# A change to a kernel

A Trainium2 kernel in raw Bass. Each change is traced through the code before it is run; then its result is given, and at the end why.

## The inputs

From the reference program:

~~~python
kernel_name = 'mk_flamingo_gated_d4_seqx_r4_a23e6f'
~~~

The reference program's inputs, by name, type and shape:

~~~text
x: float32 [8, 256, 256]
ctx_1024: float32 [8, 256, 256]
mask_BxS2_bf1: bool [8, 256]
g_xattn: float32 [4]
g_ffn: float32 [4]
L0_ffn_w_gate: float32 [704, 256]
L0_ffn_w_up: float32 [704, 256]
L0_ffn_w_down: float32 [256, 704]
L1_xattn_Wq: float32 [256, 1024]
L1_xattn_Wk: float32 [256, 1024]
L1_xattn_Wv: float32 [256, 1024]
L1_xattn_Wo: float32 [1024, 256]
L1_xattn_bo: float32 [256]
L1_ffn_gate_W: float32 [8, 256]
L1_ffn_w1_e: float32 [8, 256, 1024]
L1_ffn_w3_e: float32 [8, 256, 1024]
L1_ffn_w2_e: float32 [8, 1024, 256]
L1_ffn_w1_s: float32 [8, 256, 128]
L1_ffn_w3_s: float32 [8, 256, 128]
L1_ffn_w2_s: float32 [8, 128, 256]
L2_xattn_W_out: float32 [256, 256]
L2_xattn_b_out: float32 [256]
L2_ffn_w_gate: float32 [768, 256]
L2_ffn_w_up: float32 [768, 256]
L2_ffn_w_down: float32 [256, 768]
L3_ffn_w_gate: float32 [1024, 256]
L3_ffn_w_up: float32 [1024, 256]
L3_ffn_w_down: float32 [256, 1024]
~~~

## The kernel

This version passes the check below. Parts that the changes do not touch are left out, as marked.

~~~python
from contextlib import ExitStack
import concourse.bass as bass
from concourse import mybir
P = 128
F32 = mybir.dt.float32
F32R = mybir.dt.float32r
BF16 = mybir.dt.bfloat16
U32 = mybir.dt.uint32
I32 = mybir.dt.int32
I16 = mybir.dt.int16
U16 = mybir.dt.uint16
U8 = mybir.dt.uint8
# ... lines 13 to 15 left out
B, S, D = 8, 256, 256
TILES = B * S // P
KD = D // P
LN_EPS = 1e-5
# ... lines 20 to 22 left out
class Chain:
    def __init__(self, sem, per):
        self.sem, self.per = sem, per
    def turn(self, eng, n):
        self.eng, self.n, self.j = eng, n, 0
        return self
    def link(self, ins):
        ins.then_inc(self.sem, 1)
        self.j += 1
        assert self.j <= self.per
        self.eng.wait_ge(self.sem, self.n * self.per + self.j)
# ... lines 34 to 36 left out
    def sb(self, name, shape, dt=F32):
        return self.ctx.enter_context(self.nc.sbuf_tensor(name, shape, dt))
    def sem(self, name):
        return self.ctx.enter_context(self.nc.semaphore(name))
# ... lines 41 to 59 left out
    def sb(self, name, shape, dt=F32):
        return self.ctx.enter_context(self.nc.sbuf_tensor(f"{self.name}_{name}", shape, dt))
    def ps(self, name, shape, dt=F32):
        return self.ctx.enter_context(self.nc.psum_tensor(f"{self.name}_{name}", shape, dt))
    def sem(self, name):
        self.sems.append(self.nc.alloc_semaphore(f"{self.name}_{name}"))
        return self.sems[-1]
# ... lines 67 to 83 left out
        for lag, step in steps:
# ... lines 85 to 100 left out
class Norm:
    def __init__(self, core, st, slots=2):
        self.core, self.nc, self.slots = core, core.nc, slots
        self.stats = st.sb("ln_stats", [P, slots, 6])
        self.mv = st.sb("ln_mean_var", [P, slots, 2])
        self.rstd = st.sb("ln_rstd", [P, slots])
# ... lines 107 to 135 left out
    def gpsimd_rstd_two(self, pool, t):
# ... lines 137 to 141 left out
        nc.gpsimd.tensor_tensor(self.rstd[:, s:s + 2], self.rstd[:, s:s + 2],
                                self.core.minus_half[:, :].broadcast_to([P, 2]), ALU.pow).then_inc(self.rstd_ready, 2)
# ... lines 144 to 147 left out
    def vector_apply(self, dve, t, par):
        dve.wait_ge(self.rstd_ready, t + 1)
        self.nc.vector.tensor_scalar(self.core.xn[:, t, :], self.core.x[:, t, :], self.mv[:, par, 0:1],
                                     self.rstd[:, par:par + 1], ALU.subtract, ALU.mult).then_inc(self.done, 1)
# ... lines 152 to 159 left out
        self.ps = [st.ps(f"{name}{k}", [P, 512]) for k in range(n)]
# ... lines 161 to 192 left out
        before = [b + c for b, c in zip(self.base, self.count)]
# ... lines 194 to 198 left out
class KeysValues:
    PER = 8
    ALL = B * PER
    RING = 4
# ... lines 203 to 208 left out
        core.c_list = nc.dram_tensor("turned_context", [B, P, KD, S], F32, kind="Internal").ap()
        self.c_list = core.c_list
        st = Stage(nc, ctx, "kv")
# ... lines 212 to 215 left out
        self.mask8, self.bias = st.sb("mask8", [P, B * S], U8), st.sb("bias", [P, D])
# ... lines 217 to 221 left out
        self.last = {}
# ... lines 223 to 225 left out
    def load_small(self, sp):
        sp.dma_start(self.mask8[:, :], self.ins["mask_BxS2_bf1"].rearrange("b s -> (b s)").partition_broadcast(P)
                     ).then_inc(self.small_in, 16)
        sp.dma_start(self.bias[:, :], self.ins["L1_xattn_bo"].partition_broadcast(P)).then_inc(self.small_in, 16)
# ... lines 230 to 236 left out
        self.last[bank] = u
# ... lines 238 to 250 left out
    def keep(self, act, u, ps):
# ... lines 252 to 264 left out
        self.nc.scalar.activation(dst, ps[:, :], ACT.Copy).then_inc(self.kept, 1)
# ... lines 266 to 282 left out
def stage_fast_attention(nc, core, ins):
    TEMP = 32.0
    kv = core.kv
    tg = core.tg[:, 0:1]
    with ExitStack() as ctx:
        first = Norm(core, Stage(nc, ctx, "load"), 4)
        st = Stage(nc, ctx, "fa")
# ... lines 290 to 295 left out
        total, rtot = st.sb("total", [P, 2, KD]), st.sb("rtot", [P, 2, KD])
# ... lines 297 to 367 left out
        def _(act):
# ... lines 369 to 371 left out
            nc.scalar.activation(core.tg[:, :], graw[:, :], ACT.Tanh).then_inc(tanh_done, 1)
            nc.scalar.preload_act_table(ACT.Exp)
            def copy(b):
                act.wait_ge(vt_ps, b + 1)
                nc.scalar.activation(kv.cT[:, b, :, :], ps_t[:, b % 2, :, :], ACT.Copy).then_inc(kv.cT_ready, 1)
            def exponent(b):
# ... lines 378 to 380 left out
                for ct in range(KD):
                    nc.scalar.activation(attn[:, b % 2, ct, :], ps_s[:, b % 2, ct, :], ACT.Exp, scale=1.0 / TEMP,
                                         bias=nb[:, b % 2, ct:ct + 1],
                                         accum_out=total[:, b % 2, ct:ct + 1]).then_inc(exp_done, 1)
# ... lines 385 to 394 left out
        def _(pool):
            nc.gpsimd.memset(core.minus_half[:, :], -0.5).then_inc(const_a, 1)
            nc.gpsimd.memset(core.eps[:, :], LN_EPS)
            nc.gpsimd.memset(core.ident[:, :], 0.0).then_inc(const_a, 1)
# ... lines 399 to 413 left out
        def _(dve):
# ... lines 415 to 430 left out
            def divide(b):
                par = b % 2
                dve.wait_ge(exp_done, KD * (b + 1))
                nc.vector.reciprocal(rtot[:, par, :], total[:, par, :]).then_inc(recip, 1)
# ... lines 435 to 465 left out
class Fp4:
# ... lines 467 to 469 left out
    def __init__(self, nc, st, name, width, once=False):
        self.nc, self.width, self.nb = nc, width, width // self.BLOCK
        nb = self.nb
        self.amax, self.scale = st.sb(f"{name}_amax", [P, nb]), st.sb(f"{name}_scale", [P, nb])
# ... lines 474 to 480 left out
        self.step = st.sem(f"{name}_step")
# ... lines 482 to 484 left out
    def wide(self, ap):
# ... lines 486 to 493 left out
    def invert(self, dve, n):
        dve.wait_ge(self.step, n * self.STEPS + 2)
        self.nc.vector.reciprocal(self.rscale[:, :], self.scale[:, :]).then_inc(self.step, 1)
# ... lines 497 to 512 left out
    def round_up(self, dve, n):
        dve.wait_ge(self.step, n * self.STEPS + 7)
        self.nc.vector.scalar_tensor_tensor(self.up[:, :], self.above[:, :], self.HALF_MAGIC, self.a[:, :],
                                            ALU.add, ALU.add).then_inc(self.step, 1)
    def round_down(self, dve, n):
        dve.wait_ge(self.step, n * self.STEPS + 8)
        self.nc.vector.scalar_tensor_tensor(self.down[:, :], self.above[:, :], self.HALF_MAGIC, self.up[:, :],
                                            ALU.add, ALU.subtract).then_inc(self.step, 1)
# ... lines 521 to 530 left out
        st = Stage(nc, ctx, "f4n")
# ... lines 532 to 548 left out
def stage_fp4_ffn(nc, core, ins):
    tg = core.tg[:, 4:5]
# ... lines 551 to 555 left out
    with ExitStack() as outer:
# ... lines 557 to 559 left out
        offset = sto.sb("offset", [P, 1])
        quant_x, xq = Fp4(nc, sto, "q", D), sto.sb("xq", [P, 2, D])
        with ExitStack() as ctx:
# ... lines 563 to 567 left out
            ps = st.ps("ps", [P, 2, 4 * P])
# ... lines 569 to 637 left out
            def _(pool):
                nc.gpsimd.memset(offset[:, :], -Fp4.HALF_MAGIC).then_inc(offset_ready, 1)
# ... lines 640 to 663 left out
            def _(act):
# ... lines 665 to 667 left out
                def copy(g0, g1):
                    for g in range(g0, g1):
                        blocks, out = parts[g]
                        act.wait_ge(filled, g + 1)
                        nc.scalar.activation(out, ps[:, g % 2, 0:len(blocks) * P], ACT.Copy).then_inc(copied, 1)
# ... lines 673 to 687 left out
        with ExitStack() as ctx:
# ... lines 689 to 691 left out
            xT = st.sb("xT", [P, 2, KD, P])
# ... lines 693 to 695 left out
            ps_x = st.ps("ps_x", [P, 512])
# ... lines 697 to 702 left out
            x_ps, xT_ready = st.sem("x_ps"), st.sem("xT_ready")
# ... lines 704 to 720 left out
            def _(pe):
# ... lines 722 to 724 left out
                def turn_x(t, par):
                    pe.wait_ge(quant.ready, t + 1)
                    if not isinstance(t, int) or t >= 1:
                        pe.wait_ge(xT_ready, t)
# ... lines 729 to 731 left out
                    last.then_inc(x_ps, 1)
                def gate_up(t, par):
                    pe.wait_ge(xT_ready, t + 1)
# ... lines 735 to 781 left out
            def _(act):
                def copy_x(t, par):
                    act.wait_ge(x_ps, t + 1)
                    if later(t):
                        act.wait_ge(gu_ps, 2 * (t - 1))
                    nc.scalar.activation(xT[:, par, :, :].rearrange("p k n -> p (k n)"), ps_x[:, 0:D], ACT.Copy
                                         ).then_inc(xT_ready, 1)
# ... lines 789 to 794 left out
                def copy_h(t, par):
                    for c in range(2):
# ... lines 797 to 799 left out
                        nc.scalar.activation(hT[:, par, 3 * c:3 * c + 3, :].rearrange("p k n -> p (k n)"),
                                             ps_h[:, 0:3 * P], ACT.Copy).then_inc(hT_ready, 1)
# ... lines 802 to 892 left out
def stage_cross_attention(nc, core, ins):
# ... lines 894 to 898 left out
    tg = core.tg[:, 1:2]
    kv = core.kv
    with ExitStack() as ctx:
        st = Stage(nc, ctx, "ca")
# ... lines 903 to 905 left out
        bias, mask8 = kv.bias, kv.mask8
        mask_add = st.sb("mask_add", [P, B, S], BF16)
        xT = st.sb("xT", [P, KD, S])
# ... lines 909 to 1038 left out
        def _(act):
            wm, wt = Walk(main, act), Walk(turned, act)
            def fill(b, kind, n):
# ... lines 1042 to 1052 left out
                else:
                    nc.scalar.activation(qT[:, b % 2, 2 * n:2 * n + 2, :].rearrange("p k s -> p (k s)"), ps[:, :],
                                         ACT.Copy, scale=SCALE).then_inc(empty, 1)
            ahead = {}
            def exponent(g, e_):
                wm.when_read(ahead[g, e_])
                for it in range(2):
                    n = 2 * e_ + it
                    nc.scalar.activation(e[:, g % 3, e_, it, :], scored[:, g % 2, e_, it, :], ACT.Exp, scale=-1.0,
                                         bias=neg_max[:, g % 2, n:n + 1], accum_out=sums[:, g % 2, n:n + 1]
# ... lines 1063 to 1083 left out
        def _(dve):
            wm, wt = Walk(main, dve), Walk(turned, dve)
            dve.wait_ge(kv.small_in, 32)
            nc.vector.tensor_scalar(mask_add[:, :, :].rearrange("p b s -> p (b s)"), mask8[:, :], -1.0, -NEG,
                                    ALU.add, ALU.mult).then_inc(mask_ready, 1)
            dve.wait_ge(mask_ready, 1)
            nc.vector.tensor_scalar(bias[:, :], bias[:, :], tg, None, ALU.mult).then_inc(bias_ready, 1)
# ... lines 1091 to 1145 left out
        def _(pool):
            pool.wait_ge(bias_ready, 1)
            with pool.Fori(0, TILES) as t:
                nc.gpsimd.tensor_tensor(core.x[:, t, :], core.x[:, t, :], bias[:, :], ALU.add).then_inc(bias_added, 1)
# ... lines 1150 to 1152 left out
        st = Stage(nc, ctx, "nw")
        int_ff, bit_ff = ins["L2_ffn_w_gate"].shape[0], ins["L3_ffn_w_gate"].shape[0]
        self.int_wT, self.int_wdT = st.sb("int_wT", [P, 2, KD, int_ff]), st.sb("int_wdT", [P, int_ff // P, D])
# ... lines 1156 to 1160 left out
class LocalParts:
    DH, RT = 16, 4
    def __init__(self, nc, core, ins, ctx):
        self.nc, self.ins, self.core = nc, ins, core
        st = Stage(nc, ctx, "lp")
        self.const, self.loaded = core.next_weights.local_const, core.next_weights.local_in
        self.wo, self.bias = st.sb("wo", [P, KD, D]), st.sb("bias", [P, D])
# ... lines 1168 to 1171 left out
    def load(self, sp):
        sp.dma_start(self.wo[:, :, :], self.ins["L2_xattn_W_out"].rearrange("(r p) k -> p r k", p=P)
                     ).then_inc(self.loaded, 16)
        sp.dma_start(self.bias[:, :], self.ins["L2_xattn_b_out"].partition_broadcast(P)).then_inc(self.loaded, 16)
    def gpsimd_constants(self, pool):
# ... lines 1177 to 1199 left out
        nc.gpsimd.tensor_copy(self.ident16[:, :], self.core.ident[:, :]).then_inc(const, 1)
    def wait_constants(self, eng):
        eng.wait_ge(self.const, 17)
def stage_moe(nc, core, ins):
    E = ins["L1_ffn_gate_W"].shape[0]
# ... lines 1205 to 1220 left out
    LAST = TOP * TILES + E
# ... lines 1222 to 1224 left out
    with ExitStack() as ctx:
        st = Stage(nc, ctx, "me")
# ... lines 1227 to 1233 left out
        xT = st.sb("xT", [P, KD, TILES * P])
# ... lines 1235 to 1237 left out
        ex, total, rtotal = st.sb("ex", [P, TILES, E]), st.sb("total", [P, TILES]), st.sb("rtotal", [P, TILES])
# ... lines 1239 to 1244 left out
        before = st.sb("before", [P, P], BF16)
# ... lines 1246 to 1263 left out
        ps_x, ps_y, ps_l, ps_r = (st.ps(n, [P, 512]) for n in ("ps_x", "ps_y", "ps_l", "ps_r"))
        gw_in, ws_in, w_in = st.sem("gw_in"), st.sem("ws_in"), [st.sem(f"w_in{j}") for j in range(2)]
        const, cleared = st.sem("const"), st.sem("cleared")
        gw_ps, gw_ready, turned, xT_ready = (st.sem(n) for n in ("gw_ps", "gw_ready", "turned", "xT_ready"))
        logits_ps, shifted_ready, exp_done = (st.sem(n) for n in ("logits_ps", "shifted_ready", "exp_done"))
        both_ready, counts_ps, slots_ready = (st.sem(n) for n in ("both_ready", "counts_ps", "slots_ready"))
        scattered, steps = st.sem("scattered"), Chain(st.sem("steps"), 200)
        x_in, x_ps, x_ready = st.sem("x_in"), st.sem("x_ps"), st.sem("x_ready")
        gate_ps, up_ps, silu_done, y_ps, y_read = (st.sem(n) for n in ("gate_ps", "up_ps", "silu_done", "y_ps", "y_read"))
# ... lines 1273 to 1279 left out
        rows_in, adds, x_done = [st.sem(f"rows_in{j}") for j in range(BUFS)], Chain(st.sem("adds"), 1), st.sem("x_done")
# ... lines 1281 to 1296 left out
        def _(sp):
# ... lines 1298 to 1307 left out
            def segment(e, e_next):
                lo, hi = bound(sp, e), bound(sp, e + 1)
                behind = nc.s_assert_within(lo + 1, 1, LAST)
                sp.wait_ge(x_ps, behind)
# ... lines 1312 to 1315 left out
                with sp.Fori(behind, hi) as k:
                    sp.wait_ge(x_ps, k + 1)
# ... lines 1318 to 1325 left out
            sp.dma_start(x_list.rearrange("(t p) d -> p t d", p=P),
                         zeros[:, :].unsqueeze(1).broadcast_to([P, LAST + 1, D])).then_inc(cleared, 16)
            sp.dma_start(y_list[TOP * TILES * P:ROWS, :].rearrange("(t p) d -> p t d", p=P),
                         zeros[:, :].unsqueeze(1).broadcast_to([P, E + 1, D])).then_inc(cleared, 16)
# ... lines 1330 to 1346 left out
        def _(pe):
# ... lines 1348 to 1363 left out
            def turn_x(k):
# ... lines 1365 to 1368 left out
                last.then_inc(x_ps, 1)
# ... lines 1370 to 1422 left out
            for n in range(TILES // 2):
                if n >= 4:
                    pe.wait_ge(xT_ready, n - 3)
# ... lines 1426 to 1436 left out
            for t in range(TILES):
                pe.wait_ge(xT_ready, t // 2 + 1)
# ... lines 1439 to 1468 left out
        def _(act):
            nc.scalar.preload_act_table(ACT.Exp)
            banks = (ps_g[0], ps_g[1], ps_u[0], ps_u[1])
            for n in range(TILES // 2):
                act.wait_ge(turned, n + 1)
                nc.scalar.activation(xT[:, :, 2 * n * P:2 * (n + 1) * P],
                                     banks[n % 4][:, :].rearrange("p (k n) -> p k n", k=KD), ACT.Copy
                                     ).then_inc(xT_ready, 1)
# ... lines 1477 to 1485 left out
            def copy_x(k):
                act.wait_ge(x_ps, k + 1)
                nc.scalar.activation(x_turned[:, :, :].rearrange("p k n -> p (k n)"), ps_x[:, 0:D], ACT.Copy
                                     ).then_inc(x_ready, 1)
# ... lines 1490 to 1493 left out
            def copy_next(w, at, end):
                for g in range(first_part[w] + at, first_part[w] + end):
                    out = int_parts(w)[g - first_part[w]][1]
                    act.wait_ge(next_ps, g + 1)
                    nc.scalar.activation(out, next_banks[g % 2][:, 0:out.shape[1]], ACT.Copy).then_inc(next_copied, 1)
# ... lines 1499 to 1522 left out
        def _(dve):
# ... lines 1524 to 1528 left out
            def add_shared(t, filled, n, done):
                dve.wait_ge(filled, n)
                nc.vector.scalar_tensor_tensor(core.x[:, t, :], ps_y[:, 0:D], shared_gate[:, :], core.x[:, t, :],
                                               ALU.mult, ALU.add).then_inc(done, 1)
# ... lines 1533 to 1547 left out
            def add_rows(t):
# ... lines 1549 to 1554 left out
                nc.vector.scalar_tensor_tensor(core.x[:, t, :], rows[:, t % BUFS, 1, :], gate[:, t, 1:2],
                                               core.x[:, t, :], ALU.mult, ALU.add).then_inc(x_done, 1)
# ... lines 1557 to 1578 left out
            def wide(ap):
# ... lines 1580 to 1681 left out
        def _(pool):
# ... lines 1683 to 1692 left out
            for t in range(TILES):
                for j in range(TOP):
                    nc.gpsimd.indirect_dma_start(
                        out=x_list, out_offset=bass.IndirectOffsetOnAxis(ap=slot[:, t, j:j + 1], axis=0),
                        in_=core.xn[:, t, :], in_offset=None).then_inc(scattered, 16)
# ... lines 1698 to 1712 left out
def stage_local_attention(nc, core, ins):
# ... lines 1714 to 1722 left out
    tg = core.tg[:, 2:3]
    with ExitStack() as ctx:
        st = Stage(nc, ctx, "la")
        norm = Norm(core, st)
        lp = core.local
        wo, bias, ident16, masks, own, ones = lp.wo, lp.bias, lp.ident16, lp.masks, lp.own, lp.ones
        woT = st.sb("woT", [P, KD, D])
        xT = st.sb("xT", [P, 2, KD, S])
# ... lines 1731 to 1865 left out
        def _(act):
            wt, wm = Walk(turned, act), Walk(misc, act)
            nc.scalar.preload_act_table(ACT.Exp)
            def weights():
                ps, empty = wm.drain()
                nc.scalar.activation(woT[:, :, :].rearrange("p k n -> p (k n)"), ps[:, :], ACT.Copy).then_inc(empty, 1)
# ... lines 1872 to 1877 left out
            def exponents(n, half):
                for r in SETS[half]:
                    act.wait_ge(max_done, RT * n + r + 1)
                    for j in range(4):
                        last = nc.scalar.activation(e[:, n % 2, r, j, :], scores.ps[r][:, j * P:(j + 1) * P], ACT.Exp,
                                                    bias=mx[:, n % 2, r, j:j + 1])
# ... lines 1884 to 1908 left out
        def _(dve):
# ... lines 1910 to 1914 left out
            nc.vector.tensor_scalar(bias[:, :], bias[:, :], tg, None, ALU.mult).then_inc(bias_ready, 1)
# ... lines 1916 to 1947 left out
        def _(pool):
# ... lines 1949 to 1952 left out
            def spread(n):
# ... lines 1954 to 1991 left out
def stage_int_ffn(nc, core, ins):
    FF = ins["L2_ffn_w_gate"].shape[0]
    FT = FF // P
    with ExitStack() as outer:
# ... lines 1996 to 1998 left out
        magic = keep.sb("magic", [P, 1])
# ... lines 2000 to 2002 left out
def int_gate_first(nc, core, ins, wT, wdT, scal, magic, gate, up, tern):
# ... lines 2004 to 2009 left out
    RING = 4
    WARM = 14
    CUTS = ((0, 512), (512, FF))
    with ExitStack() as ctx:
        st = Stage(nc, ctx, "ig")
        xr, xi = st.sb("xr", [P, 2, D]), st.sb("xi", [P, 2, D])
        xmax, xone, one = st.sb("xmax", [P, 1]), st.sb("xone", [1, 1]), st.sb("one", [1, P])
        part, total, inv = (st.sb(n, [P, 3]) for n in ("part", "total", "inv"))
# ... lines 2018 to 2023 left out
        unit, scale, inverse, to_int = (st.sb(n, [P, 2]) for n in ("unit", "scale", "inverse", "to_int"))
        ident16 = st.sb("ident16", [P, P], BF16)
        nat = up[:, TILES // 2:TILES, :].rearrange("p t f -> p (t f)").rearrange("p (w n) -> p w n", w=3)
        xT = core.xn
# ... lines 2028 to 2031 left out
        ps_x = st.ps("ps_x", [P, 512])
        ps = [st.ps(f"ps{j}", [P, 1024]) for j in range(2)]
# ... lines 2034 to 2040 left out
        cleared, scaled, x_ready, x_ps, xT_ready = (st.sem(n) for n in ("cleared", "scaled", "x_ready", "x_ps",
                                                                         "xT_ready"))
        w_in = [st.sem(f"w_in{w}") for w in range(3)]
        summed, reduced, clipped, bits = st.sem("summed"), st.sem("reduced"), st.sem("clipped"), Chain(st.sem("bits"), 8)
# ... lines 2045 to 2049 left out
        ends = Chain(st.sem("ends"), 20)
# ... lines 2051 to 2064 left out
        def _(pe):
            def turn_x(t):
                pe.wait_ge(x_ready, t + 1)
                if t >= 1:
                    pe.wait_ge(xT_ready, t)
# ... lines 2070 to 2072 left out
                last.then_inc(x_ps, 1)
# ... lines 2074 to 2079 left out
            def gate_product(t):
                pe.wait_ge(xT_ready, t + 1)
# ... lines 2082 to 2099 left out
            nc.tensor.transpose(ps_x[0:1, 0:P], xmax[:, :], core.ident[:, :]).then_inc(x_row, 1)
# ... lines 2101 to 2137 left out
        def _(act):
            def copy_x(t):
                act.wait_ge(x_ps, t + 1)
                nc.scalar.activation(xT[:, t, :], ps_x[:, 0:D], ACT.Copy).then_inc(xT_ready, 1)
            def keep_gate(t):
                act.wait_ge(gate_maxed, t + 1)
                nc.scalar.activation(gate[:, t, :], ps[t % 2][:, 0:FF], ACT.Copy).then_inc(gate_kept, 1)
            def keep_up(t):
                act.wait_ge(up_maxed, t + 1)
                nc.scalar.activation(up[:, t, :], ps[t % 2][:, 0:FF], ACT.Copy).then_inc(up_kept, 1)
# ... lines 2148 to 2161 left out
            def copy_next(g):
                out = parts[g][1]
                act.wait_ge(filled, g + 1)
                nc.scalar.activation(out, next_ps[g % 2][:, 0:out.shape[1]], ACT.Copy).then_inc(copied, 1)
# ... lines 2166 to 2197 left out
            def scale_h(t, par):
                if later(t):
                    act.wait_ge(h_ready, t - 1)
                nc.scalar.activation(a[:, par, :], gate[:, t, :], ACT.Identity, scale=scal[:, 13:14],
                                     bias=magic[:, :]).then_inc(a_ready, 1)
            def copy_h(t, par):
                for c in range(2):
# ... lines 2205 to 2207 left out
                    nc.scalar.activation(hT[:, par, 3 * c:3 * c + 3, :].rearrange("p k n -> p (k n)"),
                                         ps_h[c][:, 0:3 * P], ACT.Copy).then_inc(hT_ready, 1)
# ... lines 2210 to 2212 left out
        def _(dve):
            nc.vector.tensor_reduce(xmax[:, :], next_w.x_max[:, :], AX.X, ALU.max).then_inc(x_max, 1)
            nc.vector.memset(one[:, :], 1.0)
            nc.vector.memset(magic[:, :], MAGIC).then_inc(cleared, 1)
            dve.wait_ge(cleared, 1)
            dve.wait_ge(x_row, 1)
            nc.vector.tensor_reduce(xone[:, :], ps_x[0:1, 0:P], AX.X, ALU.max).then_inc(x_one, 1)
# ... lines 2220 to 2224 left out
            def quant(t):
                nc.vector.tensor_scalar(xr[:, t % 2, :], core.xn[:, t, :], scal[:, 1:2], MAGIC, ALU.mult, ALU.add
                                        ).then_inc(scaled, 1)
                if t >= 2:
                    dve.wait_ge(x_ps, t - 1)
# ... lines 2230 to 2342 left out
        def _(pool):
            nc.gpsimd.tensor_copy(ident16[:, :], core.ident[:, :]).then_inc(ident_ready, 1)
# ... lines 2345 to 2352 left out
def stage_scan(nc, core, ins):
    TB, TG = 16, 4
    NBLK, NG = S // TB, S // TG
# ... lines 2356 to 2360 left out
    with ExitStack() as outer:
        y_all = Stage(nc, outer, "sc").sb("y_all", [P, KD, B, S])
        with ExitStack() as ctx:
# ... lines 2364 to 2366 left out
            gb, first_in = keep.sb("gb", [P, 2, TB // TG, B, TG, 2 * TG]), keep.sem("first_in")
# ... lines 2368 to 2372 left out
def load_gram(sp, gd, gm, b, n):
    TB = 16
    rows = gd[b, 0:S * S].rearrange("(k s t) -> s k t", s=TB, t=S)
    return sp.dma_start(gm[b:P:B, gram_pair(n, 0):gram_pair(n, n) + 1, b, :], rows[:, 0:n + 1, TB * n:TB * (n + 1)])
def scan_products(nc, core, ins, gd, band, p0, gm, gb, first_in, LR, TB, TG):
    NG = S // TG
    RING = B
    with ExitStack() as ctx:
        st = Stage(nc, ctx, "sp")
        xT, cT = st.sb("xT", [P, B, KD, S]), st.sb("cT", [P, RING, KD, D])
        gs = st.sb("gs", [P, 2, 2, S])
        ps_x, ps_p, ps_g = (st.ps(n, [P, 2, 2, S]) for n in ("ps_x", "ps_p", "ps_g"))
        c_in = [st.sem(f"c_in{j}") for j in range(RING)]
        g_out = [st.sem(f"g_out{j}") for j in range(2)]
        turned, xT_ready, grams, products, p0_ready, gs_ready = (st.sem(n) for n in (
# ... lines 2388 to 2391 left out
        def _(sp):
# ... lines 2393 to 2400 left out
            for b in range(B):
                sp.wait_ge(g_out[b % 2], 16 * (b // 2 + 1))
                rows = gd[b, :].rearrange("(n r) -> n r", n=NG)[:, 0:TG * S].rearrange("n (i t) -> n i t", t=S)
                sp.dma_start(band[0:NG - 1, b, :, :], rows[0:NG - 1, :, 0:2 * TG]).then_inc(band_out[b % 2], 16)
                sp.dma_start(band[NG - 1, b, :, 0:TG], rows[NG - 1, :, 0:TG]).then_inc(band_out[b % 2], 16)
# ... lines 2406 to 2417 left out
        def _(pe):
            def turn(b):
                if b >= 2:
                    pe.wait_ge(xT_ready, b - 1)
                for kt in range(KD):
                    for h in range(2):
                        last = nc.tensor.transpose(ps_x[:, b % 2, kt, h * P:(h + 1) * P],
                                                   core.xn[:, 2 * b + h, kt * P:(kt + 1) * P], core.ident[:, :])
                last.then_inc(turned, 1)
            def product(ps, lhs, b):
                for h in range(2):
                    for kt in range(KD):
                        last = nc.tensor.matmul(ps[:, b % 2, h, :], lhs[:, kt, h * P:(h + 1) * P], xT[:, b, kt, :],
                                                start=(kt == 0), stop=(kt == KD - 1))
                return last
            def gram(b):
                pe.wait_ge(xT_ready, b + 1)
                if b >= 2:
                    pe.wait_ge(gs_ready, b - 1)
                product(ps_g, xT[:, b, :, :], b).then_inc(grams, 1)
# ... lines 2438 to 2451 left out
        def _(act):
            def front(b):
                act.wait_ge(turned, b + 1)
                nc.scalar.activation(xT[:, b, :, :], ps_x[:, b % 2, :, :], ACT.Copy).then_inc(xT_ready, 1)
            def back(b):
# ... lines 2457 to 2459 left out
                nc.scalar.activation(gs[:, b % 2, :, :], ps_g[:, b % 2, :, :], ACT.Copy, scale=LR).then_inc(gs_ready, 1)
# ... lines 2461 to 2463 left out
            front(0)
            front(1)
            for b in range(B):
                back(b)
                if b + 2 < B:
                    front(b + 2)
# ... lines 2470 to 2472 left out
                dve.wait_ge(products, b + 1)
                nc.vector.tensor_scalar(p0[:, :, b:b + 1, :].rearrange("p h o t -> p (h o) t"), ps_p[:, b % 2, :, :],
                                        1.0, None, ALU.mult).then_inc(p0_ready, 1)
def scan_steps(nc, core, gd, band, p0, gm, gb, first_in, y_all, LR, TB, TG):
    NBLK, NG = S // TB, S // TG
# ... lines 2478 to 2484 stand in the diff
        st = Stage(nc, ctx, "ss")
        v = st.sb("v", [P, C, S])
        nq = st.sb("nq", [P, 2, C])
        adds = st.sb("adds", [P, 2, C, 2 * TG])
        left = st.sb("left", [P, 2, C, 2 * TG])
        far = st.sb("far", [P, C, TG])
        az = st.sb("az", [P, 2, C, 1 + TG])
        ra = st.sb("ra", [P, C])
        z = st.sb("z", [P, 2, KD, TG, B])
        zT = st.sb("zT", [P, NBLK, KD, P])
# ... lines 2495 to 2506 stand in the diff
        z_ps, zT_ready, acc_ready, merged = (st.sem(n) for n in ("z_ps", "zT_ready", "acc_ready", "merged"))
        own = st.sem("own")
        block = ctx.enter_context(nc.Block())
        def by_batch(ap):
            return ap.rearrange("p (h b) -> p h b", b=B) if len(ap.shape) == 2 else ap.rearrange(
                "p (h b) t -> p h b t", b=B)
        @block.sync
        def _(sp):
            def load_band(k):
# ... lines 2516 to 2520 left out
                if full < PER:
                    sp.dma_start(gb[:, k % 2, full, :, :, 0:TG],
                                 band[NG - 1, :, :, 0:TG].partition_broadcast(P)).then_inc(gb_in[k % 2], 16)
            for b in range(B):
                load_gram(sp, gd, gm, b, 1).then_inc(gm_in[1], 16)
            load_band(1)
            for k in range(2, NBLK):
                for b in range(B):
                    load_gram(sp, gd, gm, b, k).then_inc(gm_in[k], 16)
                sp.wait_ge(v_ready, TB * (k - 1) + 1)
# ... lines 2531 to 2537 stand in the diff
                nc.scalar.activation(y_all[:, :, :, t], by_batch(v[:, :, t]), ACT.Sigmoid).then_inc(y_ready, 1)
                if m < SENT:
                    if i == 0 and m >= 2:
                        act.wait_ge(z_ready, m - 1)
                    nc.scalar.activation(az[:, m % 2, :, 1 + i], v[:, :, t], ACT.Sigmoid).then_inc(yz_ready, 1)
                if i == 1 and 0 < m <= SENT:
                    k, g = divmod(m - 1, PER)
                    rows = slice(32 * g, 32 * (g + 1))
# ... lines 2546 to 2558 stand in the diff
            def step(ins):
                ins.then_inc(own, 1)
                count[0] += 1
                return count[0]
            def product(out, t, c0, c1):
                m, i = divmod(t, TG)
                k, g = divmod(m, PER)
                return nc.vector.tensor_tensor(
                    by_batch(out), gb[:, k % 2, g, :, i, c0:c1].unsqueeze(1).broadcast_to([P, KD, B, c1 - c0]),
                    y_all[:, :, :, t:t + 1].broadcast_to([P, KD, B, c1 - c0]), ALU.mult)
            def decayed(out, t, src, n):
                return nc.vector.scalar_tensor_tensor(
                    out, nq[:, t % 2, :].unsqueeze(2).broadcast_to([P, C, n]), 1.0, src, ALU.add, ALU.mult)
            nq_done, summed = {}, [0]
            def square(t):
                yt = y_all[:, :, :, t]
                dve.wait_ge(y_ready, t + 1)
                nq_done[t] = step(nc.vector.scalar_tensor_tensor(by_batch(nq[:, t % 2, :]), yt, -LR, yt,
                                                                 ALU.mult, ALU.mult))
            def token(t):
                m, i = divmod(t, TG)
                behind = TG - 1 - i
                reach = behind if m == NG - 1 else behind + TG
                old = behind if i == 0 else reach
                first = old if i == TG - 1 else 1
                add, lft = adds[:, t % 2, :, :], left[:, t % 2, :, :]
                step(product(add[:, :, 0:old], t, i + 1, i + 1 + old))
                dve.wait_ge(own, max(nq_done[t], summed[0]))
                left_done = step(decayed(lft[:, :, 0:first], t, v[:, :, t + 1:t + 1 + first], first))
                if m < NG - 1:
# ... lines 2589 to 2596 left out
                nc.vector.tensor_tensor(v[:, :, t + 1:t + 1 + first], add[:, :, 0:first], lft[:, :, 0:first], ALU.add
                                        ).then_inc(v_ready, 1)
                cols = slice(t + 1 + first, t + 1 + old)
                if i == 2 and m < NG - 1:
                    c0 = (m + 1) % PER * TG
                    if m == 0:
                        past = p0[:, :, :, TG:2 * TG]
                    else:
                        past = acc[(m + 1) // PER % 2][:, :, 0:P].rearrange("p h (b t) -> p h b t", b=B)[
                            :, :, :, c0:c0 + TG]
# ... lines 2607 to 2623 left out
                if i == 0 and m < NG - 1:
                    step(product(v[:, :, TG * (m + 1):TG * (m + 2)], t, TG, 2 * TG))
                if i == TG - 1 and m < SENT:
# ... lines 2627 to 2632 left out
                    nc.vector.tensor_tensor(z[:, m % 2, :, :, :].rearrange("p h i b -> p h b i"),
                                            by_batch(az[:, m % 2, :, 1:1 + TG]),
                                            by_batch(ra[:, :].unsqueeze(2)).broadcast_to([P, KD, B, TG]), ALU.mult
                                            ).then_inc(z_ready, 1)
                if old > first:
                    dve.wait_ge(own, left_done)
                    step(nc.vector.tensor_tensor(v[:, :, cols], add[:, :, first:old], lft[:, :, first:old], ALU.add))
# ... lines 2640 to 2642 left out
            nc.vector.tensor_copy(by_batch(v[:, :, 0:TG]), p0[:, :, :, 0:TG]).then_inc(v_ready, 1)
# ... lines 2644 to 2653 left out
        def _(pe):
            def start_block(n):
                for h in range(KD):
                    nc.tensor.matmul(acc[n % 2][:, h, 0:P], core.ident[:, :], p0[:, h, :, TB * n:TB * (n + 1)],
# ... lines 2658 to 2663 left out
            def group(n, m, c0):
                k, g = divmod(m, PER)
                rows = slice(32 * g, 32 * (g + 1))
                for h in range(KD):
                    last = nc.tensor.matmul(
                        acc[n % 2][:, h, 0:P].rearrange("p (b t) -> p b t", b=B)[:, :, c0:TB],
                        zT[rows, k, h, :], gm[rows, gram_pair(n, k), :, c0:TB],
                        start=False, stop=True, skip_group_check=True)
                return last
            def busy(passes):
# ... lines 2674 to 2685 stand in the diff
            for m in range(SENT):
                k, g = divmod(m, PER)
                rows = slice(32 * g, 32 * (g + 1))
                ahead = k + 2 if g >= 2 else k + 1
                share = [n for n in range(ahead - 1) if (2 if n == ahead - 2 else QUARTER[n]) == (g - 2) % PER]
# ... lines 2691 to 2694 left out
                for h in range(KD):
                    last = nc.tensor.matmul(ps_z[m % 2][rows, h * P:(h + 1) * P],
                                            z[:, m % 2, h, :, :].rearrange("p i b -> p (i b)"), core.ident[:, :],
# ... lines 2698 to 2700 left out
                if g == 2 and ahead < NBLK:
                    pe.wait_ge(gm_in[ahead], 16 * B)
                    start_block(ahead)
                elif g != 2 and share:
                    early = 1
# ... lines 2706 to 2711 stand in the diff
                else:
                    group(k + 1, m, 0).then_inc(acc_ready, 1)
                if g < 2 and k + 1 < NBLK:
                    if m == 0:
                        pe.wait_ge(gm_in[1], 16 * B)
                    group(k + 1, m, 0)
# ... lines 2718 to 2750 stand in the diff
    HALF = FF // 2
    AMAX = 127.0
    tg = core.tg[:, 3:4]
    next_w = core.next_weights
    wT, wdT, wscale = next_w.bit_wT, next_w.bit_wdT, next_w.bit_scale
    with ExitStack() as ctx:
        st = Stage(nc, ctx, "bt")
        norm = Norm(core, st)
        magic = st.sb("magic", [P, 2])
# ... lines 2760 to 2765 left out
        xT = st.sb("xT", [P, 2, KD, P], BF16)
        sg, hp, ha = (st.sb(n, [P, 2, FF]) for n in ("sg", "hp", "ha"))
        hT = st.sb("hT", [P, 2, FT, P], BF16)
        ps_x = st.ps("ps_x", [P, 512])
# ... lines 2770 to 2776 left out
        xa_ready, x_ps, xT_ready = st.sem("xa_ready"), st.sem("x_ps"), st.sem("xT_ready")
        gate_ps, up_ps, sg_ready, hp_ready = (st.sem(n) for n in ("gate_ps", "up_ps", "sg_ready", "hp_ready"))
# ... lines 2779 to 2783 left out
        FIRST, LAST = 1, 8
# ... lines 2785 to 2807 left out
        def _(pe):
# ... lines 2809 to 2818 left out
            def turn_x(t):
                pe.wait_ge(xa_ready, t + 1)
                if t >= 1:
                    pe.wait_ge(xT_ready, t)
# ... lines 2823 to 2825 left out
                last.then_inc(x_ps, 1)
            def product(t, w, banks, sem, read):
                pe.wait_ge(xT_ready, t + 1)
                for c in range(2):
                    if t >= 1:
                        pe.wait_ge(read, 2 * t + c - 1)
                    for kt in range(KD):
                        last = nc.tensor.matmul(banks[c][:, :], xT[:, t % 2, kt, :],
# ... lines 2834 to 2838 left out
            def up_product(t):
                product(t, 1, ps_u, up_ps, hp_ready)
            def turn_h(t):
                for c in range(2):
# ... lines 2843 to 2845 left out
                    for j in range(FT // 2):
                        f = c * FT // 2 + j
                        last = nc.tensor.transpose(ps_h[c][:, j * P:(j + 1) * P], ha[:, t % 2, f * P:(f + 1) * P],
                                                   core.ident[:, :])
# ... lines 2850 to 2869 left out
        def _(act):
            nc.scalar.preload_act_table(ACT.Silu)
            act.wait_ge(const, 5)
            def scale_x(t):
                if t >= AHEAD:
                    act.wait_ge(norm.done, rest(t) + 1)
                act.wait_ge(x_small, X_SMALL * t + 1)
                if t >= 2:
# ... lines 2878 to 2883 stand in the diff
                    act.wait_ge(gate_ps, 2 * t + c + 1)
                    if t >= 2:
                        act.wait_ge(hp_ready, 2 * (t - 1) - 1 + c)
                    nc.scalar.activation(sg[:, t % 2, c * HALF:(c + 1) * HALF], ps_g[c][:, :], ACT.Silu,
                                         scale=cgu[:, t, 0:1]).then_inc(sg_ready, 1)
            def scale_h(t):
# ... lines 2890 to 2892 left out
                for c in range(2):
                    cols = slice(c * HALF, (c + 1) * HALF)
                    nc.scalar.activation(ha[:, t % 2, cols], hp[:, t % 2, cols], ACT.Identity,
                                         scale=to_int[:, t:t + 1], bias=magic[:, 0:1]).then_inc(ha_ready, 1)
            def copy_h(t):
                for c in range(2):
# ... lines 2899 to 2901 left out
                    nc.scalar.activation(hT[:, t % 2, c * FT // 2:(c + 1) * FT // 2, :].rearrange("p k n -> p (k n)"),
                                         ps_h[c][:, :], ACT.Identity, bias=magic[:, 1:2]).then_inc(hT_ready, 1)
# ... lines 2904 to 2910 left out
        def _(dve):
            nc.vector.memset(magic[:, 0:1], MAGIC).then_inc(const, 1)
            nc.vector.memset(magic[:, 1:2], -MAGIC).then_inc(const, 1)
# ... lines 2914 to 2916 left out
            nc.vector.tensor_scalar(c_out[:, :], core.tg[:, 7:8], wscale[:, 2:3], 1.0 / AMAX, ALU.mult, ALU.mult
                                    ).then_inc(c_out_ready, 1)
            def copy_x(t):
                dve.wait_ge(x_ps, t + 1)
                if t >= 2:
                    dve.wait_ge(up_ps, 2 * (t - 1))
                nc.vector.tensor_scalar(xT[:, t % 2, :, :].rearrange("p k n -> p (k n)"), ps_x[:, 0:D], MAGIC, None,
                                        ALU.subtract).then_inc(xT_ready, 1)
            def join(t):
                dve.wait_ge(y_ps, rest(t) + 1)
                residual(nc, dve, core, tg, ps_yo[:, 0:D], tile(t), y_added)
            def normalise(t):
                dve.wait_ge(norm.rstd_ready, rest(t) + 1)
                nc.vector.tensor_scalar(core.xn[:, tile(t), :], core.x[:, tile(t), :], norm.mv[:, t % 2, 0:1],
                                        norm.rstd[:, t % 2:t % 2 + 1], ALU.subtract, ALU.mult).then_inc(norm.done, 1)
            def x_range(t):
                if t >= AHEAD:
                    dve.wait_ge(norm.done, rest(t) + 1)
                nc.vector.tensor_reduce(xmax[:, t:t + 1], core.xn[:, tile(t), :], AX.X, ALU.max, apply_absolute_value=True
# ... lines 2936 to 2942 left out
            def product(t):
                for c in range(2):
                    cols = slice(c * HALF, (c + 1) * HALF)
                    dve.wait_ge(sg_ready, 2 * t + c + 1)
                    dve.wait_ge(up_ps, 2 * t + c + 1)
# ... lines 2948 to 2989 left out
        def _(pool):
# ... lines 2991 to 3007 left out
            def rstd(t):
# ... lines 3009 to 3016 left out
        core = Core(nc, ctx)
        core.out = out
        core.x = core.sb("x_res", [P, TILES, D])
        core.xn = core.sb("x_norm", [P, TILES, D])
        core.ident = core.sb("ident", [P, P])
        core.minus_half = core.sb("minus_half", [P, 1])
        core.eps = core.sb("eps", [P, 1])
        core.carrier = core.sb("carrier", [P, CARRIERS])
        core.tg = core.sb("tanh_g", [P, 8])
# ... lines 3026 to 3061 left out
~~~

## The check

Each version is built for the chip and then run in the instruction-level simulator with its race detector on. The run must end, and the outputs must be finite and agree with the reference within bounds. A version can fail by a data race, a semaphore race, a deadlock, NaN or inf, wrong values, a read of memory that it has not written, or a refusal by the build. The simulator fills memory that was never written with NaN and refuses most reads of bytes that still belong to an earlier tile.

## Change 1, to the kernel above

~~~diff
--- before.py
+++ after.py
@@ -2478,7 +2478,7 @@
     PER = TB // TG
     C = KD * B
     SENT = NG - 2
-    FRONT = tuple(NG // 2 + 1 + 4 * j for j in range(B // 2))
+    FRONT = NG // 2 + 1
     PASSES = 28
     QUARTER = (0, 1, 0, 1, 2, 3, 0, 1, 0, 1, 2, 3, 0, 1, 2, 3)
     with ExitStack() as ctx:
@@ -2495,12 +2495,13 @@
         ps_z = [st.ps(f"ps_z{j}", [P, 512]) for j in range(2)]
         acc = [st.ps(f"acc{j}", [P, KD, 512]) for j in range(2)]
         idle = st.ps("idle", [P, 512])
-        ps_f = st.ps("ps_f", [P, 2, KD, P])
+        ps_f = st.ps("ps_f", [P, 512])
         int_wT = core.next_weights.int_wT
-        joined = int_wT[:, 0, 0, 0:2 * D].rearrange("p (n d) -> p n d", n=2)
-        folded = int_wT[:, 0, 1, 0:2 * P].rearrange("p (n k) -> p n k", n=2)
-        mean, rstd = st.sb("mean", [P, 2, 1]), st.sb("rstd", [P, 2, 1])
-        f_ps, f_read, front = st.sem("f_ps"), st.sem("f_read"), Chain(st.sem("front"), 23)
+        scaled_ident, squares = int_wT[:, 0, 0, 0:P], int_wT[:, 0, 0, P:P + D]
+        total, spread = st.sb("total", [P, B]), st.sb("spread", [P, B])
+        minus_mean, rstd, offset = st.sb("minus_mean", [P, B]), st.sb("rstd", [P, B]), st.sb("offset", [P, B])
+        ident_scaled, f_ps, f_read = st.sem("ident_scaled"), st.sem("f_ps"), st.sem("f_read")
+        mean_ready, squared, front = st.sem("mean_ready"), st.sem("squared"), Chain(st.sem("front"), 3)
         gb_in = [st.sem(f"gb_in{j}") for j in range(2)]
         gm_in = [st.sem(f"gm_in{n}") for n in range(NBLK)]
         v_ready, y_ready, yz_ready, z_ready = (st.sem(n) for n in ("v_ready", "y_ready", "yz_ready", "z_ready"))
@@ -2531,7 +2532,25 @@
                 load_band(k)
         @block.scalar
         def _(act):
+            nc.scalar.activation(scaled_ident, core.ident[:, :], ACT.Copy, scale=core.tg[:, 3:4]).then_inc(ident_scaled, 1)
             nc.scalar.preload_act_table(ACT.Sigmoid)
+            def front_join(j):
+                act.wait_ge(f_ps, j + 1)
+                nc.scalar.activation(core.x[:, 2 * j, :], ps_f[:, 0:D], ACT.Copy, accum_out=total[:, j:j + 1]
+                                     ).then_inc(f_read, 1)
+            def front_square(j):
+                act.wait_ge(mean_ready, j + 1)
+                nc.scalar.activation(squares, core.x[:, 2 * j, :], ACT.Square, bias=minus_mean[:, j:j + 1],
+                                     accum_out=spread[:, j:j + 1]).then_inc(squared, 1)
+            def front_norm(j):
+                act.wait_ge(front.sem, front.per * (j + 1))
+                nc.scalar.activation(core.xn[:, 2 * j, :], core.x[:, 2 * j, :], ACT.Identity, scale=rstd[:, j:j + 1],
+                                     bias=offset[:, j:j + 1])
+            def front_slot(n):
+                for step, behind in ((front_join, 0), (front_square, 2), (front_norm, 4)):
+                    j, k = divmod(n - behind, 3)
+                    if k == 0 and 0 <= j < B:
+                        step(j)
             for t in range(S):
                 m, i = divmod(t, TG)
                 act.wait_ge(v_ready, t + 1)
@@ -2546,13 +2565,8 @@
                     act.wait_ge(z_ps, m)
                     nc.scalar.activation(zT[rows, k, :, :].rearrange("p h n -> p (h n)"),
                                          ps_z[(m - 1) % 2][rows, 0:KD * P], ACT.Copy).then_inc(zT_ready, 1)
-                if i == 2 and m - 1 in FRONT:
-                    j = FRONT.index(m - 1)
-                    act.wait_ge(f_ps, j + 1)
-                    if j >= 1:
-                        act.wait_ge(front.sem, front.per * j)
-                    nc.scalar.activation(joined, ps_f[:, :, :, :].rearrange("p n h k -> p n (h k)"), ACT.Copy,
-                                         scale=core.tg[:, 3:4]).then_inc(f_read, 1)
+                if i in (0, TG - 1):
+                    front_slot(2 * (m - FRONT) + i // 2 - 1)
         @block.vector
         def _(dve):
             count = [0]
@@ -2674,12 +2688,16 @@
                 for _ in range(passes // 2):
                     nc.tensor.matmul(idle[:, 0:P], core.ident[:, :], core.ident[:, :], start=True, stop=True)
             def turn_front(j):
-                pe.wait_ge(y_ready, S // 2)
-                if j >= 1:
+                if j == 0:
+                    pe.wait_ge(y_ready, S // 2)
+                    pe.wait_ge(ident_scaled, 1)
+                else:
                     pe.wait_ge(f_read, j)
-                for n in range(2):
-                    for h in range(KD):
-                        last = nc.tensor.transpose(ps_f[:, n, h, :], y_all[:, h, 2 * j + n, 0:P], core.ident[:, :])
+                for h in range(KD):
+                    nc.tensor.matmul(ps_f[:, h * P:(h + 1) * P], y_all[:, h, j, 0:P], scaled_ident,
+                                     start=True, stop=False)
+                    last = nc.tensor.matmul(ps_f[:, h * P:(h + 1) * P], core.ident[:, :],
+                                            core.x[:, 2 * j, h * P:(h + 1) * P], start=False, stop=True)
                 last.then_inc(f_ps, 1)
             start_block(0)
             start_block(1)
@@ -2706,6 +2724,9 @@
                     whole(ahead, share[0])
                 else:
                     busy(4)
+                for j in range(B):
+                    if m == FRONT - 1 + (3 * j) // 2:
+                        turn_front(j)
                 pe.wait_ge(zT_ready, m + 1)
                 if g < 2:
                     group(k, m, TG * (g + 2)).then_inc(acc_ready, 1)
@@ -2718,33 +2739,19 @@
                 for s in share[early:]:
                     whole(ahead, s)
                 real = 12 + 4 * len(share[early:]) + (4 if g < 2 and k + 1 < NBLK else 0)
-                if m in FRONT:
-                    turn_front(FRONT.index(m))
-                    real += 4
                 busy(max(0, PASSES - real))
         @block.gpsimd
         def _(pool):
-            def fold(link, wide, out):
-                link(nc.gpsimd.tensor_tensor(folded[:, :, :], wide[:, :, 0:P], wide[:, :, P:D], ALU.add))
-                n = P // 2
-                while n > 1:
-                    link(nc.gpsimd.tensor_tensor(folded[:, :, 0:n], folded[:, :, 0:n], folded[:, :, n:2 * n], ALU.add))
-                    n //= 2
-                link(nc.gpsimd.tensor_tensor(out, folded[:, :, 0:1], folded[:, :, 1:2], ALU.add))
-            for j in range(B // 2):
+            for j in range(B):
                 link = front.turn(pool, j).link
-                x, xn = core.x[:, 4 * j:4 * j + 3:2, :], core.xn[:, 4 * j:4 * j + 3:2, :]
                 pool.wait_ge(f_read, j + 1)
-                link(nc.gpsimd.tensor_tensor(x, x, joined[:, :, :], ALU.add))
-                fold(link, x, mean[:, :, :])
-                link(nc.gpsimd.tensor_scalar(mean[:, :, :], mean[:, :, :], 1.0 / D, None, ALU.mult))
-                link(nc.gpsimd.tensor_tensor(xn, x, mean[:, :, :].broadcast_to([P, 2, D]), ALU.subtract))
-                link(nc.gpsimd.tensor_tensor(joined[:, :, :], xn, xn, ALU.mult))
-                fold(link, joined[:, :, :], rstd[:, :, :])
-                link(nc.gpsimd.tensor_scalar(rstd[:, :, :], rstd[:, :, :], 1.0 / D, LN_EPS, ALU.mult, ALU.add))
-                link(nc.gpsimd.tensor_tensor(rstd[:, :, :], rstd[:, :, :],
-                                             core.minus_half[:, :].unsqueeze(1).broadcast_to([P, 2, 1]), ALU.pow))
-                link(nc.gpsimd.tensor_tensor(xn, xn, rstd[:, :, :].broadcast_to([P, 2, D]), ALU.mult))
+                nc.gpsimd.tensor_scalar(minus_mean[:, j:j + 1], total[:, j:j + 1], -1.0 / D, None, ALU.mult
+                                        ).then_inc(mean_ready, 1)
+                pool.wait_ge(mean_ready, j + 1)
+                pool.wait_ge(squared, j + 1)
+                link(nc.gpsimd.tensor_scalar(rstd[:, j:j + 1], spread[:, j:j + 1], 1.0 / D, LN_EPS, ALU.mult, ALU.add))
+                link(nc.gpsimd.tensor_tensor(rstd[:, j:j + 1], rstd[:, j:j + 1], core.minus_half[:, :], ALU.pow))
+                link(nc.gpsimd.tensor_tensor(offset[:, j:j + 1], minus_mean[:, j:j + 1], rstd[:, j:j + 1], ALU.mult))
 def stage_tail(nc, core, ins, y_all):
     FF = ins["L3_ffn_w_gate"].shape[0]
     FT = FF // P
@@ -2878,6 +2885,12 @@
                     act.wait_ge(x_ps, t - 1)
                 nc.scalar.activation(xa[:, t % 2, :], core.xn[:, tile(t), :], ACT.Identity, scale=x127[:, t:t + 1],
                                      bias=magic[:, 0:1]).then_inc(xa_ready, 1)
+            def copy_x(t):
+                act.wait_ge(x_ps, t + 1)
+                if t >= 2:
+                    act.wait_ge(up_ps, 2 * (t - 1))
+                nc.scalar.activation(xT[:, t % 2, :, :].rearrange("p k n -> p (k n)"), ps_x[:, 0:D], ACT.Identity,
+                                     bias=magic[:, 1:2]).then_inc(xT_ready, 1)
             def gate_silu(t):
                 act.wait_ge(x_small, X_SMALL * t + 3)
                 for c in range(2):
~~~

### Trace

1. Hunks in order.
 - `FRONT` goes from a tuple to the int `NG // 2 + 1`.
 - `ps_f` goes from `[P, 2, KD, P]` to `[P, 512]`. `joined`/`folded`/`mean` go. `scaled_ident`/`squares` take `int_wT` columns 0:128 and 128:384. Five `[P, B]` tensors come in, with semaphores `ident_scaled`, `mean_ready`, `squared`, and `front` with 3 links instead of 23.
 - ACT gets the scaled identity, `front_join`, `front_square`, `front_norm` and `front_slot`.
 - The ACT block under `i == 2 and m - 1 in FRONT` becomes a `front_slot` call at i = 0 and 3.
 - `turn_front` becomes four matmuls per batch, called before `pe.wait_ge(zT_ready, m + 1)`. The old call goes.
 - Pool shrinks to four small instructions per batch.
 - The tail's ACT block gets a `copy_x`.

2. Space. PSUM: `ps_z` 2 banks, `acc` 2 x `[P, 2, 512]` = 4, `idle` 1, `ps_f` 1, total 8 of 8. The old `ps_f` was also 512 fp32, so nothing grew. SBUF goes from two 8-byte tensors to five of 32 bytes. The borrowed columns end at 384, where the old ones ended at 512, and `int_wT` is F32 by `sb`'s default.

3. Are the borrowed bytes free this early? `scaled_ident` is now written at the stage's start, where `joined` was first written at m = 34. `int_wT` holds weights for the integer FFN, a stage that precedes the scan. The printed lines of `scan_products` and `scan_steps` name it nowhere else. Some lines of both are left out, but the printed code shows no competing use.

4. The matmuls. `y_all[:, h, j, 0:P]` is stationary with K = channel and M = token; `scaled_ident` is moving. The output is y[token, channel] times `tg`, since the identity's row c carries `tg` of partition c. The second matmul adds `core.x[:, 2 * j, h * P:(h + 1) * P]` through the identity. Tile 2j holds tokens 0..127 of batch j (S = 256, P = 128), so the rows agree. Over j = 0..7 the tiles are 0, 2, ..., 14, the same set as the old `4 * j:4 * j + 3:2` for j = 0..3.

5. Does `start=True` of h = 1 spoil h = 0, both being in one bank? The Trainium skill's PSUM page says that a first matmul clears the written bits of the whole bank, not the data. The order is h0 start, h0 add, h1 start, h1 add. The h0 group has received its add before the clear, and h1's first matmul sets its own columns' bits before its add. The two groups are never open together, so the sums stand.

6. Who writes the operands? `scaled_ident` comes from ACT with `.then_inc(ident_scaled, 1)`, and PE waits for 1 at j = 0. `y_all` columns below 128 are covered by `pe.wait_ge(y_ready, S // 2)`, with one increment per t. Later j follow on the same queue. `core.ident` and `core.tg` are from earlier stages.

7. Schedule. NG = 64, FRONT = 33, SENT = 62. PE turns j at m = 32 + 3j//2: 32, 33, 35, 36, 38, 39, 41, 42, all below 62. ACT's slot is n = 2(m-33)-1 at i = 0 and 2(m-33) at i = 3. Join j is at n = 3j: (33, i3), (35, i0), (36, i3), (38, i0), (39, i3), (41, i0), (42, i3), (44, i0). Square is at n = 3j+2 and norm at 3j+4; residues 0, 2, 1 mod 3 give one step a slot. The first norm, n = 4, is at m = 35, i = 3; the last, n = 25, at m = 46, i = 0. Negative n give negative j and are skipped. All eight run.

8. Can PE and ACT lock? PE at m = 33 waits `f_read` 1, set by join 0 at t = 135. Join 0 waits `f_ps` 1, issued in PE's m = 32 trip before its `zT_ready` wait. ACT reaches t = 135 through `v_ready` 136; at i == 2 the DVE takes `past` for group m + 1 = 34, so by recurrence order the newest group it needs is m = 32, whose product PE does before m = 33. The exact DVE wait is left out. PE then waits `zT_ready` 34, which ACT gives at t = 137, after join 0. No circle there.

9. Middle and end. Turn 3 at PE m = 36 waits `f_read` 3 from join 2 at t = 147; join 2 waits `f_ps` 3 from PE m = 35. Turn 4 at m = 38 waits join 3 at t = 152, in the same group's first token. Turn 7 at m = 42 waits join 6 at t = 171, which waits `f_ps` 7 from m = 41. Join 7 at t = 176 waits m = 42's turn. Each join depends on an earlier PE trip, and each turn on an ACT token no later than its group's last, before the next `zT` copy. The order holds throughout.

10. Bank sharing on `ps_f`. ACT reads after `f_ps >= j + 1`, attached to the last of four matmuls, and the TensorE page states that matmuls complete in program order. PE rewrites after `f_read >= j`. Reads and writes alternate with both directions waited for. The join's write of `core.x[:, 2 * j, :]` after PE's read is ordered by the same `f_ps`.

11. ACT after ACT. The square reads `core.x` that the join wrote; it waits `mean_ready >= j + 1`, which Pool raises after `f_read >= j + 1`. That is a completion chain, not just queue order. `squares` is overwritten at every j: the mean of j on Pool comes after Pool waited for `squared >= j`, so square j follows the completion of square j-1. The norm waits `front.sem >= 3(j + 1)`, which follows `squared`. The `xn` tile has no other printed access in this stage, and the norm's missing increment leaves only the next stage as a reader, past the end of this Block. That Block's exit code is not printed; the last norm at m = 46 has over 60 tokens of ACT work behind it.

12. Pool. `total` is read after `f_read`; `minus_mean` after its own `mean_ready` wait; `spread` after `squared`. The links run rstd, pow, offset; each `link` waits `n * 3 + j` before the next, so the in-place pow and the offset read finished values. Three links match `per` = 3, and `assert self.j <= self.per` holds. Each new semaphore has one incrementing engine. All operands are SBUF, `[P, 1]` against `[P, 1]`.

13. Arithmetic. Copy's accumulator gives the row sum; `minus_mean` = -sum/256. Square with that bias gives the centred squares, whose sum over 256 plus `LN_EPS`, to the power -0.5, is `rstd`. Identity with scale `rstd` and bias -mean·rstd is (x-mean)·rstd. This equals the old result. The accumulator, pointer scale and pointer bias are ordinary ACTIVATE operands by the ScalarE page, and the needed table is loaded before a function outside the active set, so Square returns a correct value.

14. The tail's `copy_x`. DVE's function of that name stays. The ACT lines that follow are unchanged and partly left out. They worked with no ACT-local `copy_x`, so nothing there is likely to call the new definition. If it is uncalled, it emits nothing and `xT_ready` keeps one writer.

15. Weighing. No printed access is found unordered, unwritten or out of range, and no wait is short of its increments. The riskiest new access is the reuse of `ps_f` with `core.x` in the two-matmul accumulation, closed by `pe.wait_ge(f_read, j)` and `act.wait_ge(f_ps, j + 1)`. What remains is possible trouble in unseen lines, such as another use of `int_wT`. The forecast is that the version will pass.

Verdict before the run: it passes the check (chance of passing: 87 in 100).

### Result

The version passed the check. It also gave the right result on a Trainium2 chip.

## Why change 1 passed

A near version deadlocked:

~~~text
DeadlockException: Deadlock detected!
simulate(): machine quiescent with 46 timeline(s) still parked — deadlock:
  core 0 I-14702: parked on SemWait { wait: SyncWait { sync_type: semaphore, id: 127, ant_name: Some("ss_v_ready"), wait_mode: sem_ge_imm, wait_value: Some(145), wait_reg: None }, receive_overhead_ns: 0 }
  core 0 I-15265: parked on SemWait { wait: SyncWait { sync_type: semaphore, id: 104, ant_name: Some("ss_f_ps"), wait_mode: sem_ge_imm, wait_value: Some(1), wait_reg: None }, receive_overhead_ns: 8 }
[cut]
~~~

From that version to this one:

~~~diff
--- before.py
+++ after.py
@@ -2725,4 +2725,7 @@
                 else:
                     busy(4)
+                for j in range(B):
+                    if m == FRONT - 1 + (3 * j) // 2:
+                        turn_front(j)
                 pe.wait_ge(zT_ready, m + 1)
                 if g < 2:
@@ -2737,8 +2740,4 @@
                     whole(ahead, s)
                 real = 12 + 4 * len(share[early:]) + (4 if g < 2 and k + 1 < NBLK else 0)
-                for j in range(B):
-                    if m == FRONT + (3 * j) // 2:
-                        turn_front(j)
-                        real += 4
                 busy(max(0, PASSES - real))
         @block.gpsimd
~~~

The easiest place to break is the order between `front_join(0)` on ACT and `turn_front(0)` on PE. With `FRONT` = 33, join 0 runs at m = 33, i = 3, token 135, and stops at `act.wait_ge(f_ps, j + 1)` for 1. ACT issues the copy that raises `zT_ready` to 34 only at token 137 (m = 34, i = 1).

The near version called `turn_front(0)` at m = 33, in the lines after `pe.wait_ge(zT_ready, m + 1)`. So PE needed `zT_ready` 34 before the turn, while ACT needed the turn before token 137: a circle. The message fits: I-15265 is parked on `ss_f_ps` 1, likely ACT's join 0. I-14702 on `ss_v_ready` 145 is likely a follower, the sync queue's `sp.wait_ge(v_ready, TB * (k - 1) + 1)` at k = 10. The message does not print PE's wait.

In this version `if m == FRONT - 1 + (3 * j) // 2:` puts turn 0 at m = 32, before the wait for 33, which ACT meets at token 133. Later turns wait only for joins that precede the next `zT` copy. The rule comes from the code: a queue blocked at a wait cannot issue what stands behind it.

The trace in hindsight. The forecast was right. Steps 7 to 9 decided it, above all step 8: turn 0 at m = 32, join 0 at token 135, `zT_ready` 34 at token 137; all eight turns and joins recount the same. Steps 3, 8, 11 and 14 rested partly on left-out lines: other uses of `int_wT`, the DVE's wait on the accumulated product, the Block's exit, and ACT's calls around the tail's `copy_x`. The result shows that none of these broke the run; whether that `copy_x` is called stays unprinted. The trace named no fault.

To carry over. When work is added to two in-order queues that already signal each other, number the loop trips and check that each producer is issued before any wait whose increment stands behind its consumer on the other queue.
